# A change to a kernel

A Trainium2 kernel in raw Bass. Each change is traced through the code before it is run; then its result is given, and at the end why.

## The inputs

The reference program's inputs, by name, type and shape:

~~~text
x: float32 [2048, 256]
adj: int32 [2048, 2048]
L0_gnn_x2: float32 [2048, 256]
L0_gnn_v: float32 [2048, 256]
L1_gnn_in_W: float32 [256, 256]
L1_gnn_in_b: float32 [256]
L1_gnn_out_W: float32 [256, 256]
L1_gnn_out_b: float32 [256]
L1_gnn_r_W: float32 [256, 768]
L1_gnn_r_b: float32 [256]
L1_gnn_z_W: float32 [256, 768]
L1_gnn_z_b: float32 [256]
L1_gnn_h_W: float32 [256, 768]
L1_gnn_h_b: float32 [256]
L1_gnn_o1_W: float32 [256, 256]
L1_gnn_o1_b: float32 [256]
L1_gnn_o2_W: float32 [256, 256]
L1_gnn_o2_b: float32 [256]
L2_gnn_W_self: float32 [256, 256]
L2_gnn_b_self: float32 [256]
L2_gnn_W_nb: float32 [256, 256]
L2_gnn_b_nb: float32 [256]
L2_gnn_W_comb: float32 [512, 256]
L2_gnn_b_comb: float32 [256]
L3_gnn_WQ: float32 [256, 256]
L3_gnn_WK: float32 [256, 256]
L3_gnn_WV: float32 [256, 256]
L3_gnn_we: float32 [1, 32]
L3_gnn_be: float32 [1]
~~~

## The kernel

This version passes the check below. Parts that the changes do not touch are left out, as marked.

~~~python
from contextlib import ExitStack
import concourse.bass as bass
from concourse import mybir
ALU = mybir.AluOpType
ACT = mybir.ActivationFunctionType
F32 = mybir.dt.float32
F16 = mybir.dt.float16
BF16 = mybir.dt.bfloat16
I32 = mybir.dt.int32
AX_X = mybir.AxisListType.X
P = 128
N = 2048
D = 256
H = 8
HD = D // H
NT = N // P
DC = D // P
CW = 512
NC = N // CW
STEPS = 5
GATES = 3
EPS = 1e-5
BIG = 2.0 ** 100
STATE_SCALE = 1024.0
def split_halves(nc, eng, hi, lo, src, scale, hi_done):
    nc.vector.tensor_scalar(hi, src, scale, None, ALU.mult).then_inc(hi_done[0], 1)
    hi_done[1] += 1
    eng.wait_ge(hi_done[0], hi_done[1])
    return nc.vector.scalar_tensor_tensor(lo, src, scale, hi, ALU.mult, ALU.subtract)
HG = P // HD
def stack_head(queue, h, stack, hi, lo, order, done):
    fc, r = divmod(h, HG)
    for g, half in enumerate(order):
        queue.dma_start(stack[g * HD:(g + 1) * HD, h, :],
                        (hi, lo)[half][r * HD:(r + 1) * HD, fc, :]).then_inc(done, 16)
    return 16 * len(order)
Q_ORDER = (0, 0, 1, 1)
K_ORDER = (0, 1, 0, 1)
def masked_attention(nc, name, qs, ks, vs, X, adj_in, adj, hard, scale, out_scale, score_bias,
                     hot=None, stacks=(), x_rows=None):
    adj_tiles = adj.rearrange("(t p) n -> t p n", p=P)
    PAIRS = NT // 2
    UNITS = 2 * H
    LAST = PAIRS - 1
    TW = 1024 if hard else 512
    TC = N // TW
    SC = 2
    SW = N // SC
    NB = 4
    CREDIT = 2 * SC * H
    BANKS = [0, 1] if hard else [0, 1, 2, 0, 1, 2, 0, 2]
    EARLY = 2 if hard else 3
    OB = 2 if hard else 1
    low = -2.0 ** 60 if hard else -BIG
    PT = F16 if hard else F32
    with ExitStack() as ctx:
        def sb(n, shape, dt):
            return ctx.enter_context(nc.sbuf_tensor(name + n, shape, dt))
        def sem(n):
            return ctx.enter_context(nc.semaphore(name + n))
        mask = sb("mask", [P, 2, N], F32)
        S = sb("S", [P, NB, N], F32)
        pt_hi = sb("pt_hi", [P, 2, N], F16)
        pt_lo = None if hard else sb("pt_lo", [P, 2, N], F16)
        mn = sb("mn", [P, NB, SC], F32)
        sums = sb("sums", [P, 2, H], F32)
# ... lines 67 to 72 stand in the diff
        ps_O = ctx.enter_context(nc.psum_tensor(name + "psO", [P, OB, H, 2 * HD], F32))
        adj_landed = [sem(f"adj_landed{b}") for b in range(2)]
        adj_used = sem("adj_used")
        scores_ready = sem("scores_ready")
        masked = sem("masked")
# ... lines 78 to 84 stand in the diff
        o_used = sem("o_used")
        ident_ready = sem("ident_ready")
        unbiased = sem("unbiased") if hard else None
        first_mask = sem("first_mask")
        stack_landed = [sem(f"stack_landed{h}") for h in range(1, H)] if stacks else []
        x_landed = sem("x_landed")
        passed_dve = sem("passed_dve")
        passed_pool = sem("passed_pool")
        tail = sem("tail")
        block = ctx.enter_context(nc.Block())
        def spot(i, j):
            return UNITS * i + j, j, j % H, 2 * i + j // H
        def bank(b, c):
# ... lines 98 to 103 stand in the diff
            prologue()
            slot(0, 0)
            slot(0, 1)
            with eng.Fori(0, LAST) as i:
                for j in range(2, UNITS + 2):
                    slot(i, j)
            for j in range(2, UNITS + 2):
                slot(LAST, j)
        def previous(i, j, n):
            return not isinstance(i, int) or 0 <= UNITS * i + j - n < UNITS * PAIRS
        @block.sync
        def _(sp):
            if stacks:
                for h in range(1, H):
                    for stack in stacks:
                        stack_head(sp, h, *stack, stack_landed[h - 1])
            if x_rows is not None:
                for landed in stack_landed:
                    sp.wait_ge(landed, 16 * 4 * len(stacks))
                sp.dma_start(X[:], x_rows).then_inc(x_landed, 16)
            with sp.Fori(1, PAIRS) as i:
                for b in range(2):
                    sp.wait_ge(adj_used, 2 * i + b - 1)
                    sp.dma_start(adj_in[:, b, :],
                                 adj_tiles[bass.ds(2 * i + b, 1)].rearrange("o p n -> (o p) n")
                                 ).then_inc(adj_landed[b], 16)
        @block.gpsimd
        def _(pool):
            pool.memset(ident[:], 0.0).then_inc(ident_ready, 1)
# ... lines 133 to 159 stand in the diff
                u, b, h, q = spot(i, j)
                if stacks and 0 < j < H and chunks[0] == 0 and (not isinstance(i, int) or i == 0):
                    pe.wait_ge(stack_landed[h - 1], 16 * 4 * len(stacks))
                for c in chunks:
                    pe.wait_ge(masked, CREDIT - SC + SC * u + c + 1)
                    for k in range(SW // CW):
                        col = c * SW + k * CW
                        last = nc.tensor.matmul(ps_S[:, c, k * CW:(k + 1) * CW],
                                                qs[:, h, bass.ds(q * P, P)] if not isinstance(q, int)
                                                else qs[:, h, q * P:(q + 1) * P],
                                                ks[:, h, col:col + CW], start=True, stop=True)
                    last.then_inc(scores_ready, 1)
            def flip(i, j, c):
                u, b, h, q = spot(i, j)
# ... lines 174 to 183 stand in the diff
                last.then_inc(transposed, 1)
            def weigh(i, j):
                u, b, h, q = spot(i, j)
                if hard:
# ... lines 188 to 194 stand in the diff
                for t in range(NT):
                    for half in halves:
                        last = nc.tensor.matmul(ps_O[:, (j // H) % OB, h, :], half[:, b % 2, t * P:(t + 1) * P],
                                                vs[:, t, h, :], start=(t == 0 and half is pt_hi),
                                                stop=(t == NT - 1 and half is halves[-1]))
                last.then_inc(pv_done, 1)
            def slot(i, j):
                if valid(i, j):
                    for c in range(EARLY):
                        flip(i, j, c)
                if valid(i, j + 2):
                    scores(i, j + 2, [1])
                if previous(i, j, 1):
                    weigh(i, j - 1)
                if valid(i, j):
                    for c in range(EARLY, TC):
                        flip(i, j, c)
                if valid(i, j + 3):
                    scores(i, j + 3, [0])
            def prologue():
                pe.sem_inc(transposed, NB * TC)
                pe.sem_inc(pv_done, 2)
                pe.wait_ge(ident_ready, 2)
                for j in range(2):
                    scores(0, j, [0, 1])
                scores(0, 2, [0])
            run(pe, prologue, slot)
        @block.scalar
        def _(act):
            def exponent(i, j):
                u, b, h, q = spot(i, j)
                at = b % NB
                act.wait_ge(masked, CREDIT + SC * (u + 1))
                if hard:
                    act.wait_ge(transposed, TC * (u + 1))
                    nc.scalar.activation(hot[:, at, :], S[:, at, :], ACT.Exp, bias=mn[:, at, 1:2],
                                         scale=-1.0).then_inc(probs_ready, 1)
                else:
                    nc.scalar.activation(S[:, at, :], S[:, at, :], ACT.Exp, bias=mn[:, at, 1:2], scale=-1.0,
                                         accum_out=sums[:, (j // H) % 2, h:h + 1]).then_inc(probs_ready, 1)
            def high(i, j, c):
                u, b, h, q = spot(i, j)
                act.wait_ge(transposed, NB * TC + TC * u + c + 1)
                if c == 0:
# ... lines 239 to 244 stand in the diff
                nc.scalar.activation(o_low[:, (j // H) % 2, :, :], ps_O[:, (j // H) % OB, :, HD:2 * HD], ACT.Copy
                                     ).then_inc(olow_ready, 1)
            def slot(i, j):
# ... lines 248 to 253 stand in the diff
                    high(i, j, 0 if hard else TC - 1)
                if previous(i, j, 1) and (j - 1) % H == H - 1:
                    low_out(i, j - 1)
            def prologue():
# ... lines 258 to 263 stand in the diff
        def _(dve):
            def mask_chunk(i, j, c):
                u, b, h, q = spot(i, j)
                if h == 0 and c == 0:
                    dve.wait_ge(adj_used, q + 1)
                if c == 0:
                    if hard:
                        dve.wait_ge(probs_ready, u + 1)
                    else:
                        dve.wait_ge(transposed, TC * (u + 1))
                if c:
                    dve.wait_ge(masked, CREDIT + SC * u + c)
                dve.wait_ge(scores_ready, SC * u + c + 1)
                dve.sem_inc(passed_dve, 1)
                cols = slice(c * SW, (c + 1) * SW)
                nc.vector.tensor_tensor_reduce(S[:, b % NB, cols], ps_S[:, c, :], mask[:, (j // H) % 2, cols], -scale,
                                               mn[:, b % NB, 0:1] if c else -scale * low / 2 if hard else 3.0e38,
                                               ALU.add, ALU.min, accum_out=mn[:, b % NB, c:c + 1]).then_inc(masked, 1)
            def take_half(i, j):
                u, b, h, q = spot(i, j)
                dve.wait_ge(transposed, NB * TC + TC * (u + 1))
                dve.wait_ge(pv_done, u + 1)
                nc.vector.tensor_copy(pt_hi[:, b % 2, TW:2 * TW], ps_T[:, bank(b, 1)[0], :]).then_inc(half_read[1], 1)
            def low_half(i, j, c):
                u, b, h, q = spot(i, j)
                cols = slice(c * TW, (c + 1) * TW)
                dve.wait_ge(hi_ready, TC * u + c + 1)
                nc.vector.tensor_tensor(pt_lo[:, b % 2, cols], ps_T[:, bank(b, c)[0], :], pt_hi[:, b % 2, cols],
                                        ALU.subtract).then_inc(banks_used, 1)
            def add_halves(i, j):
                u, b, h, q = spot(i, j)
                at = (j // H) % 2
                dve.wait_ge(olow_ready, q + 1)
                nc.vector.tensor_tensor(o_sum[:, at], ps_O[:, (j // H) % OB, :, 0:HD], o_low[:, at], ALU.add
                                        ).then_inc(o_used, 1)
                if not hard:
                    nc.vector.reciprocal(rinv[:, at, :], sums[:, at, :]).then_inc(tail, 1)
            def normalise(i, j):
                u, b, h, q = spot(i, j)
                at = (j // H) % 2
                dve.wait_ge(tail, 2 * q + 1)
                dve.wait_ge(o_used, OB + q + 1)
                nc.vector.tensor_tensor(o_sum[:, at], o_sum[:, at],
                                        rinv[:, at, :].rearrange("p (h o) -> p h o", o=1).broadcast_to([P, H, HD]),
                                        ALU.mult).then_inc(tail, 1)
            def add_to_x(i, j):
                u, b, h, q = spot(i, j)
                at = (j // H) % 2
                if hard:
                    dve.wait_ge(o_used, OB + q + 1)
                else:
                    dve.wait_ge(tail, 2 * q + 2)
                if x_rows is not None:
                    dve.wait_ge(x_landed, 16)
                xq = X[:, q, :] if isinstance(q, int) else X[:, bass.ds(q, 1), :].rearrange("p o d -> p (o d)")
                nc.vector.scalar_tensor_tensor(xq, o_sum[:, at].rearrange("p h d -> p (h d)"), out_scale, xq,
                                               ALU.mult, ALU.add)
            def slot(i, j):
                ending = previous(i, j, 2) and (j - 2) % H == H - 1
                if valid(i, j + 2):
                    mask_chunk(i, j + 2, 0)
# ... lines 325 to 331 stand in the diff
                if ending and not hard:
                    normalise(i, j - 2)
                if valid(i, j + 2):
                    mask_chunk(i, j + 2, 1)
                if not hard and valid(i, j):
                    low_half(i, j, 2)
                    low_half(i, j, 3)
                if ending:
                    add_to_x(i, j - 2)
            def prologue():
                dve.sem_inc(masked, CREDIT)
# ... lines 343 to 349 stand in the diff
                    first.then_inc(unbiased, 1)
                    dve.wait_ge(unbiased, 1)
                    first = nc.vector.tensor_scalar(mask[:, 0, :], mask[:, 0, :], score_bias, None, ALU.add)
                first.then_inc(first_mask, 1)
                dve.wait_ge(first_mask, 1)
                for j in range(2):
                    for c in range(SC):
                        mask_chunk(0, j, c)
            run(dve, prologue, slot)
def layer_norm(nc, name, X, ident=None, XT=None, halves=None, saved=None, beside=None, update=None):
    SAVES = 4
    PART = NT // SAVES
    with ExitStack() as ctx:
        def sb(n, shape, dt):
            return ctx.enter_context(nc.sbuf_tensor(name + n, shape, dt))
        def sem(n):
            return ctx.enter_context(nc.semaphore(name + n))
        stats = sb("stats", [P, NT, 6], F32)
        mean_var = sb("mean_var", [P, NT, 2], F32)
        eps = sb("eps", [P, 1], F32)
        std = sb("std", [P, NT], F32)
        rstd = sb("rstd", [P, NT], F32)
        if update is not None:
            jobs, func, bias, YT = update
            ps_y = ctx.enter_context(nc.psum_tensor(name + "ps_y", [P, 4, CW], F32))
            ps_back = ctx.enter_context(nc.psum_tensor(name + "ps_back", [P, 2, 2, D], F32))
            y_made = sem("y_made")
            y_ready = sem("y_ready")
            y_back = sem("y_back")
            x_updated = sem("x_updated")
        stats_done = sem("stats_done")
        moments_done = sem("moments_done")
        std_done = sem("std_done")
        rstd_done = sem("rstd_done")
        eps_done = sem("eps_done")
        normed = sem("normed")
        if XT is not None:
            ps = ctx.enter_context(nc.psum_tensor(name + "ps", [P, 2, CW], F32))
            flipped = sem("flipped")
            read = sem("read")
            hi_done = sem("hi_done")
        if saved is not None:
            written = sem("written")
        block = ctx.enter_context(nc.Block())
        groups = [(fc, c) for c in range(NC) for fc in range(DC)]
        @block.sync
        def _(sp):
            if beside is not None:
                beside.load(sp)
            if saved is not None:
                for k in range(SAVES):
                    tiles = slice(k * PART, (k + 1) * PART)
                    sp.wait_ge(normed, (k + 1) * PART)
                    sp.dma_start(saved[:, tiles, :], X[:, tiles, :]).then_inc(written, 16)
                sp.wait_ge(written, 16 * SAVES)
        @block.tensor
        def _(pe):
            def back(c):
                for n in range(2 * c, 2 * c + 2):
                    pe.wait_ge(y_ready, DC * (c + 1))
                    if n >= 2:
                        pe.wait_ge(x_updated, n - 1)
                    for k in range(2):
                        t = 2 * n + k
                        for fc in range(DC):
                            last = nc.tensor.transpose(ps_back[:, n % 2, k, fc * P:(fc + 1) * P],
                                                       YT[:, fc, t * P:(t + 1) * P], ident[:])
                    last.then_inc(y_back, 1)
            if update is not None:
                for c in range(NC):
                    for oc in range(DC):
                        n = c * DC + oc
                        if n >= 4:
                            pe.wait_ge(y_ready, n - 3)
                        for k, (W, src) in enumerate(jobs):
                            for kc in range(DC):
                                last = nc.tensor.matmul(ps_y[:, n % 4, :], W[:, kc, oc * P:(oc + 1) * P],
                                                        src[:, kc, c * CW:(c + 1) * CW], start=(k == 0 and kc == 0),
                                                        stop=(k == len(jobs) - 1 and kc == DC - 1))
                        last.then_inc(y_made, 1)
                    if c >= 1:
                        back(c - 1)
                back(NC - 1)
            if XT is not None:
                for n, (fc, c) in enumerate(groups):
# ... lines 435 to 437 left out
                    for k in range(CW // P):
                        last = nc.tensor.transpose(ps[:, n % 2, k * P:(k + 1) * P],
                                                   X[:, c * (CW // P) + k, fc * P:(fc + 1) * P], ident[:])
                    last.then_inc(flipped, 1)
# ... lines 442 to 444 left out
        def _(act):
            if update is not None:
                for n in range(NC * DC):
                    c, oc = divmod(n, DC)
# ... lines 449 to 454 left out
            if XT is not None:
                for n, (fc, c) in enumerate(groups):
                    act.wait_ge(flipped, n + 1)
                    nc.scalar.activation(XT[:, fc, c * CW:(c + 1) * CW], ps[:, n % 2, :], ACT.Copy
# ... lines 459 to 462 left out
        def _(dve):
# ... lines 464 to 468 left out
            for n in range(NT // 2):
                pair = slice(2 * n, 2 * n + 2)
                if update is not None:
                    dve.wait_ge(y_back, n + 1)
                    nc.vector.tensor_tensor(X[:, pair, :], ps_back[:, n % 2], X[:, pair, :], ALU.add
# ... lines 474 to 485 left out
            for t in range(NT):
                nc.vector.tensor_scalar(X[:, t, :], X[:, t, :], mean_var[:, t, 0:1], rstd[:, t:t + 1],
                                        ALU.subtract, ALU.mult).then_inc(normed, 1)
            if halves is not None:
                dve.wait_ge(normed, NT)
                nc.vector.tensor_scalar(halves[:, :, 0, :], X[:, :, :], STATE_SCALE, None, ALU.mult
                                        ).then_inc(hi_done, 1)
                dve.wait_ge(hi_done, 1)
                nc.vector.scalar_tensor_tensor(halves[:, :, 1, :], X[:, :, :], STATE_SCALE, halves[:, :, 0, :],
                                               ALU.mult, ALU.subtract)
            if beside is not None:
                beside.degree_parts(dve)
class GatedWeights:
    EACH = GATES * D // 2
    def __init__(self, nc, ctx, ins, G, cparts, gate_bias, sel):
        def sb(n, shape, dt):
            return ctx.enter_context(nc.sbuf_tensor("gw_" + n, shape, dt))
        def sem(n):
            return ctx.enter_context(nc.semaphore("gw_" + n))
        self.nc, self.ins, self.G, self.cparts, self.gate_bias, self.sel = nc, ins, G, cparts, gate_bias, sel
        self.W = [sb("W0", [P, DC, D], F32), sb("W1", [P, DC, D], F32)]
        self.part = sb("part", [P, 2 * DC, GATES, D], F32)
# ... lines 508 to 511 left out
        self.ps = ctx.enter_context(nc.psum_tensor("gw_ps", [P, 2, 2, CW], F32))
        self.psc = ctx.enter_context(nc.psum_tensor("gw_psc", [6, 2, CW], F32))
# ... lines 514 to 520 left out
    def load(self, sp):
# ... lines 522 to 526 left out
        for g, n in enumerate("rzh"):
            w = ins[n + "WT"]
            sp.dma_start(self.part[:, :, g, :], w[0:2 * D, :].rearrange("(c p) f -> p c f", p=P)
# ... lines 530 to 533 left out
    def products(self, pe):
        nc, EACH = self.nc, self.EACH
        pflat = self.part[:].rearrange("p c g f -> p c (g f)")
        pe.wait_ge(self.landed, 16 * self.loads)
        pe.wait_ge(self.chain, 2)
        for half in range(2):
            for s in range(2):
                for kc in range(DC):
                    last = nc.tensor.matmul(self.psc[:, half, 0:EACH], self.bcol[:, s, kc, :],
                                            pflat[:, s * DC + kc, half * EACH:(half + 1) * EACH],
                                            start=(s == 0 and kc == 0), stop=(s == 1 and kc == DC - 1))
        last.then_inc(self.cmade, 1)
        for n in range(2 * DC):
            s, fc = divmod(n, DC)
            if n >= 2:
                pe.wait_ge(self.taken, n - 1)
            for half in range(2):
                for kc in range(DC):
                    last = nc.tensor.matmul(self.ps[:, n % 2, half, 0:EACH], self.W[s][:, kc, fc * P:(fc + 1) * P],
                                            pflat[:, s * DC + kc, half * EACH:(half + 1) * EACH],
                                            start=(kc == 0), stop=(kc == DC - 1))
            last.then_inc(self.made, 1)
    def copies(self, act):
        Gflat = self.G[:].rearrange("p c g f -> p c (g f)")
        for n in range(2 * DC):
            act.wait_ge(self.made, n + 1)
            self.nc.scalar.activation(Gflat[:, n, :].rearrange("p (a e) -> p a e", a=2),
                                      self.ps[:, n % 2, :, 0:self.EACH], ACT.Copy).then_inc(self.taken, 1)
# ... lines 562 to 574 left out
    def degree_parts(self, dve):
# ... lines 576 to 579 left out
        link(nc.vector.tensor_tensor(c_all[:], c_all[:], piece[:, 0, :], ALU.subtract))
        link(nc.vector.tensor_copy(piece[:, 1, :], c_all[:]))
        link(nc.vector.tensor_tensor(piece[:, 2, :], c_all[:], piece[:, 1, :], ALU.subtract))
        link(nc.vector.tensor_scalar(c_all[:], piece[:, 0, :], sel[:, 0:1], None, ALU.mult))
        for k in (1, 2):
            link(nc.vector.scalar_tensor_tensor(c_all[:], piece[:, k, :], sel[:, k:k + 1], c_all[:],
                                                ALU.mult, ALU.add))
        nc.vector.tensor_copy(self.cparts[:], c_all[:])
def soft_inputs(nc, xT, x2T, v, adj, adj_in, ks_stack, qs_stack, vs, in_scale):
    with ExitStack() as ctx:
        def sb(n, shape, dt):
            return ctx.enter_context(nc.sbuf_tensor("si_" + n, shape, dt))
        def sem(n):
            return ctx.enter_context(nc.semaphore("si_" + n))
        raw = [sb(f"raw{n}", [P, DC, N], F32) for n in range(2)]
        raw_v = sb("raw_v", [P, NT * H, HD], F32)
        landed = [[sem(f"landed{n}_{fc}") for fc in range(DC)] for n in range(2)]
        v_landed = sem("v_landed")
        adj_landed = sem("adj_landed")
# ... lines 599 to 604 left out
        def _(sp):
# ... lines 606 to 608 left out
            sp.dma_start(raw_v[:].rearrange("p (t h) d -> p t (h d)", h=H),
# ... lines 610 to 614 left out
            for b in range(2):
                sp.dma_start(adj_in[:, b, :], adj[b * P:(b + 1) * P, :]).then_inc(adj_landed, 16)
            sp.wait_ge(stacked, total)
            sp.wait_ge(adj_landed, 32)
# ... lines 619 to 628 left out
def build_adjacency(nc, adj, stage, A, AT, halves, kept, deg_rows, ident16):
    TPC = CW // P
    GROUP = P // NC
    TBANKS = 3
    with ExitStack() as ctx:
        row_sum = ctx.enter_context(nc.sbuf_tensor("ba_row_sum", [P, NT], F32))
        row_cols = ctx.enter_context(nc.sbuf_tensor("ba_row_cols", [P, NT, P], F16))
        ones_cols = ctx.enter_context(nc.sbuf_tensor("ba_ones_cols", [P, NC, P], F16))
        ps_T = ctx.enter_context(nc.psum_tensor("ba_ps", [P, TBANKS, 8 * P], F16))
        ps_deg = ctx.enter_context(nc.psum_tensor("ba_deg", [P, CW], F32))
# ... lines 639 to 654 left out
        def _(act):
            for t in range(NT):
                act.wait_ge(landed[t % 2], 16 * (t // 2 + 1))
                nc.scalar.activation(A[:, t, :], stage[:, t % 2, :], ACT.Copy, accum_out=row_sum[:, t:t + 1]
                                     ).then_inc(cast, 1)
        @block.tensor
        def _(pe):
            pe.wait_ge(cols_ready, 1)
            for t in range(NT):
                pe.wait_ge(cast, t + 1)
                for g in range(2):
# ... lines 666 to 668 left out
                    for k in range(8):
                        last = nc.tensor.transpose(ps_T[:, n % TBANKS, k * P:(k + 1) * P],
                                                   A[:, t, (8 * g + k) * P:(8 * g + k + 1) * P], ident16[:])
                    last.then_inc(flipped, 1)
# ... lines 673 to 683 left out
                for c in range(NC):
                    last = nc.tensor.matmul(ps_deg[:], ones_cols[:, c, :], A[:, t, c * CW:(c + 1) * CW],
                                            start=(t == 0 and c == 0), stop=(t == NT - 1 and c == NC - 1))
            last.then_inc(summed, 1)
        @block.vector
        def _(dve):
# ... lines 690 to 695 left out
            for t in range(NT):
                at = t // TPC * GROUP
                dve.wait_ge(cast, t + 1)
                nc.vector.tensor_copy(row_cols[:, t, at:at + 3], row_sum[:, t:t + 1].broadcast_to([P, 3])
                                      ).then_inc(cols_ready, 1)
                for g in range(2):
                    n = 2 * t + g
                    dve.wait_ge(flipped, n + 1)
                    nc.vector.tensor_copy(AT[:, 8 * g:8 * g + 8, t * P:(t + 1) * P],
                                          ps_T[:, n % TBANKS, :].rearrange("p (k i) -> p k i", i=P)
# ... lines 706 to 709 left out
def gated_steps(nc, A, AT, ST, halves, G, cparts, deg_rows, gate_bias, ident, work, kept):
    with ExitStack() as ctx:
        def sb(n, shape, dt):
            return ctx.enter_context(nc.sbuf_tensor("gs_" + n, shape, dt))
        def sem(n):
            return ctx.enter_context(nc.semaphore("gs_" + n))
# ... lines 716 to 723 left out
        ps_T = kept[:, DC:2 * DC, :]
# ... lines 725 to 737 left out
        TB = NT // 2
        TC = TB // NC
        LATE = list(range(TB - TC, TB))
        EARLY = list(range(TB - TC))
        READY_TILES = 2 * len(EARLY)
        def steps(eng, chunk):
            for c in range(NC):
                chunk(0, c, c, False, c == NC - 1)
            with eng.Fori(1, STEPS) as s:
                chunk(s, 0, s * NC, True, False)
                with eng.Fori(1, NC - 1) as c:
# ... lines 749 to 752 left out
        def summed_before(s, c, m):
            return kept[:, c * DC + m - DC, :] if isinstance(s, int) and c < 2 and m >= DC else None
        def columns(c):
            return slice(c * CW, (c + 1) * CW) if isinstance(c, int) else bass.ds(c * CW, CW)
        @block.tensor
        def _(pe):
            pe.sem_inc(gate_read, 2)
            pe.sem_inc(gate_ready, 1)
            def flip(s, banks, late):
                for x, b in enumerate(banks):
                    k = turn(s, late, x)
                    pe.wait_ge(lo_done, k + 1)
                    for i in range(2):
                        for fc in range(DC):
                            at, t = (i * DC + fc) * P, 2 * b + i
                            last = nc.tensor.transpose(ps_T[:, b % 2, at:at + P], ST[:, fc, t * P:(t + 1) * P],
                                                       ident[:])
                    last.then_inc(flipped, 1)
            def chunk(s, c, n, first, last_chunk):
# ... lines 772 to 774 left out
                for m in range(MB):
# ... lines 776 to 778 left out
                    for t in range(NT):
# ... lines 780 to 783 left out
                        for half in range(2):
                            last = nc.tensor.matmul(ps_msg[m], halves[:, t, half, fc * P:(fc + 1) * P],
                                                    src[:, t, columns(c)], start=(t == 0 and half == 0),
                                                    stop=(t == NT - 1 and half == 1))
                    last.then_inc(summed, 1)
                for g in range(GATES):
# ... lines 790 to 792 left out
                    for oc in range(DC):
                        k = g * DC + oc
                        pe.wait_ge(gate_read, GB * n + k + 1)
                        pe.sem_inc(passed_pe, 1)
                        out = ps_gate[:, k % 2, :]
                        cols = slice(oc * P, (oc + 1) * P)
                        nc.tensor.matmul(out, cparts[:, g * D + oc * P:g * D + (oc + 1) * P],
                                         deg_rows[:, columns(c)], start=True, stop=False)
                        if g < 2:
                            for kc in range(DC):
                                nc.tensor.matmul(out, G[:, 2 * DC + kc, g, cols], ST[:, kc, columns(c)],
                                                 start=False, stop=False)
                        for m in range(MB):
                            pe.wait_ge(msg_ready, 1 + MB * n + m + 1)
                            last = nc.tensor.matmul(out, G[:, m, g, cols], msg[:, m, :], start=False,
                                                    stop=(g < 2 and m == MB - 1))
                        if g == 2:
                            pe.wait_ge(rs_ready, DC * (n + 1))
                            for kc in range(DC):
                                last = nc.tensor.matmul(out, G[:, 2 * DC + kc, g, cols], r[:, kc, :],
                                                        start=False, stop=(kc == DC - 1))
                        last.then_inc(gate_ready, 1)
            steps(pe, chunk)
        @block.scalar
        def _(act):
            act.sem_inc(msg_ready, 1)
            def high(s, banks, late):
                for x, b in enumerate(banks):
                    act.wait_ge(flipped, turn(s, late, x) + 1)
                    nc.scalar.activation(halves[:, 2 * b:2 * b + 2, 0, :],
                                         ps_T[:, b % 2, :].rearrange("p (k f) -> p k f", k=2), ACT.Copy,
                                         scale=STATE_SCALE).then_inc(hi_done, 1)
            def chunk(s, c, n, first, last_chunk):
                if first:
                    high(s, LATE, True)
                for m in range(MB):
# ... lines 829 to 831 left out
                    else:
                        act.sem_inc(summed, 1)
                    if m == 0:
                        act.wait_ge(gate_ready, 1 + GB * n)
                    nc.scalar.activation(msg[:, m, :], ps_msg[m] if before is None else before, ACT.Copy, scale=1.0 / STATE_SCALE
# ... lines 837 to 848 left out
        def _(dve):
            dve.sem_inc(delta, 1)
            dve.sem_inc(lo_done, 2)
            def low_half(s, banks, late):
                for x, b in enumerate(banks):
                    dve.wait_ge(hi_done, turn(s, late, x) + 1)
                    nc.vector.scalar_tensor_tensor(halves[:, 2 * b:2 * b + 2, 1, :],
                                                   ps_T[:, b % 2, :].rearrange("p (k f) -> p k f", k=2), STATE_SCALE,
                                                   halves[:, 2 * b:2 * b + 2, 0, :], ALU.mult, ALU.subtract
                                                   ).then_inc(lo_done, 1)
            def chunk(s, c, n, first, last_chunk):
                if first:
                    low_half(s, LATE, True)
                st = ST[:, :, columns(c)]
                for oc in range(DC):
                    dve.wait_ge(gate_read, 2 + GB * n + oc + 1)
                    nc.vector.tensor_tensor(r[:, oc, :], r[:, oc, :], ST[:, oc, columns(c)], ALU.mult
                                            ).then_inc(rs_ready, 1)
                if last_chunk:
                    low_half(s, EARLY, False)
                dve.wait_ge(gate_read, 2 + GB * (n + 1))
                nc.vector.tensor_tensor(cand[:], cand[:], st, ALU.subtract).then_inc(delta, 1)
                dve.wait_ge(delta, 1 + 3 * n + 1)
                nc.vector.tensor_tensor(cand[:], cand[:], z, ALU.mult).then_inc(delta, 1)
# ... lines 873 to 875 left out
def feature_matmul(nc, name, YT, jobs, funcs, beside=()):
    func, bias = funcs
    with ExitStack() as ctx:
        ps = ctx.enter_context(nc.psum_tensor(name + "ps", [P, 4, CW], F32))
# ... lines 880 to 892 left out
        def _(pe):
            for n, (c, oc) in enumerate(banks):
                if n >= 4:
                    pe.wait_ge(read, n - 3)
                for k, (W, XT) in enumerate(jobs):
                    for kc in range(DC):
                        last = nc.tensor.matmul(ps[:, n % 4, :], W[:, kc, oc * P:(oc + 1) * P],
                                                XT[:, kc, c * CW:(c + 1) * CW], start=(k == 0 and kc == 0),
                                                stop=(k == len(jobs) - 1 and kc == DC - 1))
                last.then_inc(made, 1)
# ... lines 903 to 908 left out
class MeanWeights:
    def __init__(self, nc, ctx, srcs, Wx, Wa, bias):
        def sb(n, shape, dt):
            return ctx.enter_context(nc.sbuf_tensor("mw_" + n, shape, dt))
# ... lines 913 to 917 left out
        self.ps = ctx.enter_context(nc.psum_tensor("mw_ps", [P, 2, DC, D], F32))
        self.psb = ctx.enter_context(nc.psum_tensor("mw_psb", [P, DC], F32))
# ... lines 920 to 928 left out
    def products(self, pe):
# ... lines 930 to 936 left out
        for oc in range(DC):
            for s in range(2):
                for kc in range(DC):
                    last = nc.tensor.matmul(self.psb[:, oc:oc + 1], C[:, s * DC + kc, oc * P:(oc + 1) * P],
                                            self.b[:, s, kc:kc + 1], start=(s == 0 and kc == 0),
                                            stop=(s == 1 and kc == DC - 1))
        last.then_inc(self.made, 1)
# ... lines 944 to 950 left out
def mean_neighbours(nc, AT, halves, agg, deg_rows, ones16, weights):
    with ExitStack() as ctx:
        rdeg = ctx.enter_context(nc.sbuf_tensor("mn_rdeg", [P, 2, CW], F32))
        top = ctx.enter_context(nc.sbuf_tensor("mn_top", [P, 2, CW], F32))
        ps = ctx.enter_context(nc.psum_tensor("mn_ps", [P, 2, DC, CW], F32))
        ps_deg = ctx.enter_context(nc.psum_tensor("mn_ps_deg", [P, CW], F32))
# ... lines 957 to 966 left out
        def _(pe):
            for c in range(NC):
                cols = slice(c * CW, (c + 1) * CW)
                if c >= 1:
                    pe.wait_ge(chain, 2 * c - 1)
                nc.tensor.matmul(ps_deg[:], ones16[0:1, :], deg_rows[0:1, cols], start=True, stop=True
# ... lines 973 to 975 left out
                for fc in range(DC):
                    for t in range(NT):
                        for half in range(2):
                            last = nc.tensor.matmul(ps[:, c % 2, fc, :], halves[:, t, half, fc * P:(fc + 1) * P],
                                                    AT[:, t, cols], start=(t == 0 and half == 0),
                                                    stop=(t == NT - 1 and half == 1))
                    last.then_inc(made, 1)
# ... lines 983 to 985 left out
        def _(dve):
            for c in range(NC):
                dve.wait_ge(degrees, c + 1)
                nc.vector.tensor_scalar(top[:, c % 2, :], ps_deg[:], 1.0, STATE_SCALE, ALU.max, ALU.mult
# ... lines 990 to 993 left out
                for fc in range(DC):
                    dve.wait_ge(made, DC * c + fc + 1)
                    nc.vector.tensor_tensor(agg[:, fc, c * CW:(c + 1) * CW], ps[:, c % 2, fc, :], rdeg[:, c % 2, :],
                                            ALU.mult).then_inc(read, 1)
                if c == 1:
                    mean_weights.copies(dve)
def hard_inputs(nc, XT, adj, adj_in, WQT, WKT, WVT, we, be, qs, ks, vs, score_bias, q_scale, k_scale, v_scale):
    SCALING = float(HD) ** -0.5
    with ExitStack() as ctx:
        def sb(n, shape, dt):
            return ctx.enter_context(nc.sbuf_tensor("hi_" + n, shape, dt))
        def sem(n):
            return ctx.enter_context(nc.semaphore("hi_" + n))
        W = [sb(f"W{n}", [P, DC, D], F32) for n in range(3)]
        full = [sb(f"full{n}", [P, DC, N], F32) for n in range(2)]
        hi = [sb(f"hi{n}", [P, DC, N], F16) for n in range(2)]
        lo = [sb(f"lo{n}", [P, DC, N], F16) for n in range(2)]
# ... lines 1011 to 1013 left out
        ps = ctx.enter_context(nc.psum_tensor("hi_ps", [P, 4, CW], F32))
        psv = ctx.enter_context(nc.psum_tensor("hi_psv", [P, 2, CW], F32))
# ... lines 1016 to 1027 left out
        EACH = NC * DC
# ... lines 1029 to 1031 left out
        def _(sp):
# ... lines 1033 to 1038 left out
            for b in range(2):
                sp.dma_start(adj_in[:, b, :], adj[b * P:(b + 1) * P, :]).then_inc(stacked, 16)
# ... lines 1041 to 1048 left out
        def _(pe):
            def project(ms):
                for m in ms:
# ... lines 1052 to 1054 left out
                    for kc in range(DC):
                        last = nc.tensor.matmul(ps[:, m % 4, :], W[n][:, kc, oc * P:(oc + 1) * P],
                                                XT[:, kc, c * CW:(c + 1) * CW], start=(kc == 0),
                                                stop=(kc == DC - 1))
                    last.then_inc(made, 1)
            def values(ts):
                for t in ts:
                    if t >= 2:
                        pe.wait_ge(vread, t - 1)
                    for kc in range(DC):
                        last = nc.tensor.matmul(psv[:, t % 2, 0:D], XT[:, kc, t * P:(t + 1) * P], W[2][:, kc, :],
                                                start=(kc == 0), stop=(kc == DC - 1))
                    last.then_inc(vmade, 1)
# ... lines 1068 to 1073 left out
        def _(act):
            act.wait_ge(consts, 1)
            for m, (n, oc, c) in enumerate(banks):
                act.wait_ge(made, m + 1)
                cols = slice(c * CW, (c + 1) * CW)
                nc.scalar.activation(full[n][:, oc, cols], ps[:, m % 4, :], ACT.Identity,
# ... lines 1080 to 1082 left out
                nc.scalar.activation(hi[n][:, oc, cols], full[n][:, oc, cols], ACT.Copy).then_inc(high_done, 1)
        @block.vector
        def _(dve):
            def low(ms):
                for m in ms:
                    n, oc, c = banks[m]
                    cols = slice(c * CW, (c + 1) * CW)
                    dve.wait_ge(high_done, m + 1)
                    nc.vector.tensor_tensor(lo[n][:, oc, cols], full[n][:, oc, cols], hi[n][:, oc, cols],
                                            ALU.subtract).then_inc(halves_done, 1)
            def values(ts):
                for t in ts:
                    dve.wait_ge(vmade, t + 1)
                    pv = psv[:, t % 2, 0:D].rearrange("p (h d) -> p h d", h=H)
# ... lines 1097 to 1100 left out
            nc.vector.tensor_scalar(score_bias[:], be_raw[:], q_scale * k_scale, None, ALU.mult)
            nc.vector.tensor_scalar(we_col[:, 1:2], we_col[:, 0:1], k_scale, None, ALU.mult).then_inc(consts, 1)
            low(range(EACH))
            values(range(V_FIRST))
            low(range(EACH, 2 * EACH))
# ... lines 1106 to 1115 left out
def resnorm_kernel(nc, ins, out, spill):
    rows = "(t p) d -> p t d"
    ctx = ExitStack()
    with ctx:
        def sb(scope, name, shape, dt):
            return scope.enter_context(nc.sbuf_tensor(name, shape, dt))
# ... lines 1122 to 1130 left out
        G = sb(ctx, "G", [P, 3 * DC, GATES, D], F32)
        side = G[:].rearrange("p c g f -> p (c g f)")[:, 0:DC * N]
# ... lines 1133 to 1138 left out
        with ExitStack() as att:
            qs = sb(att, "qs0", [P, H, N], F16)
            ks = sb(att, "ks0", [P, H, N], F16)
            vs = sb(att, "vs0", [P, NT, H, 2 * HD], F16)
            adj_in = sb(att, "adj_in0", [P, 2, N], I32)
# ... lines 1144 to 1146 left out
            soft_inputs(nc, ins["xT"], ins["x2T"], ins["L0_gnn_v"], ins["adj"], adj_in, *stacks, vs, IN_SCALE)
            masked_attention(nc, "a0_", qs, ks, vs, X, adj_in, ins["adj"], False,
                             float(HD) ** -0.5 / IN_SCALE ** 2, 1.0 / IN_SCALE, None, stacks=stacks,
                             x_rows=ins["x"].rearrange(rows, p=P))
        with ExitStack() as graph:
            AT = sb(graph, "AT", [P, NT, N], F16)
            halves = sb(graph, "halves", [P, NT, 2, D], F16)
            ST = sb(graph, "ST", [P, DC, N], F32)
            deg_rows = sb(graph, "deg_rows", [6, N], F16)
# ... lines 1156 to 1158 left out
            with ExitStack() as propagation:
                A = sb(propagation, "A", [P, NT, N], F16)
                kept = propagation.enter_context(nc.psum_tensor("kept", [P, 2 * DC, CW], F32))
# ... lines 1162 to 1164 left out
            with ExitStack() as read_out:
# ... lines 1166 to 1168 left out
                HT = sb(read_out, "HT", [P, DC, N], F32)
# ... lines 1170 to 1175 left out
            with ExitStack() as mean:
                agg = sb(mean, "agg", [P, DC, N], F32)
                YT = sb(mean, "YT", [P, DC, N], F32)
# ... lines 1179 to 1184 left out
                XT = side.rearrange("p (c n) -> p c n", c=DC)
                layer_norm(nc, "n2_", X, ident, XT, update=([(Wx, ST), (Wa, agg)], ACT.Relu, mb, YT))
        Q_SCALE, K_SCALE, V_SCALE = 64.0, 256.0, 64.0
        with ExitStack() as att:
            qs = sb(att, "qs3", [P, H, N], F16)
            ks = sb(att, "ks3", [P, H, N], F16)
            vs = sb(att, "vs3", [P, NT, H, 2 * HD], F16)
            score_bias = sb(att, "score_bias", [P, 1], F32)
            adj_in = sb(att, "adj_in3", [P, 2, N], I32)
            hard_inputs(nc, XT, ins["adj"], adj_in, ins["WQT"], ins["WKT"], ins["WVT"], ins["L3_gnn_we"],
                        ins["L3_gnn_be"], qs, ks, vs, score_bias, Q_SCALE, K_SCALE, V_SCALE)
            masked_attention(nc, "a3_", qs, ks, vs, X, adj_in, ins["adj"], True, 2.0 ** 66, 1.0 / (V_SCALE * H),
# ... lines 1197 to 1229 left out
~~~

## The check

Each version is built for the chip and then run in the instruction-level simulator with its race detector on. The run must end, and the outputs must be finite and agree with the reference within bounds. A version can fail by a data race, a semaphore race, a deadlock, NaN or inf, wrong values, a read of memory that it has not written, or a refusal by the build. The simulator fills memory that was never written with NaN and refuses most reads of bytes that still belong to an earlier tile.

## Change 1, to the kernel above

~~~diff
--- before.py
+++ after.py
@@ -67,6 +67,7 @@
         rinv = sb("rinv", [P, 2, H], F32)
         o_low = sb("o_low", [P, 2, H, HD], F32)
         o_sum = sb("o_sum", [P, 2, H, HD], F32)
+        pt_full = None if hard else sb("pt_full", [P, 2, TW], F32)
         ident = sb("ident", [P, P], PT)
         ps_S = ctx.enter_context(nc.psum_tensor(name + "psS", [P, SC, SW], F32))
         ps_T = ctx.enter_context(nc.psum_tensor(name + "psT", [P, max(BANKS) + 1, TW], PT))
@@ -78,7 +79,9 @@
         probs_ready = sem("probs_ready")
         transposed = sem("transposed")
         hi_ready = sem("hi_ready")
+        first_used = sem("first_used")
         banks_used = sem("banks_used")
+        pool_low = sem("pool_low")
         half_read = [sem(f"half_read{c}") for c in range(2)]
         pv_done = sem("pv_done")
         olow_ready = sem("olow_ready")
@@ -98,6 +101,17 @@
             n = (TC * b + c) % len(BANKS)
             back = next(d for d in range(1, len(BANKS) + 1) if BANKS[(n - d) % len(BANKS)] == BANKS[n])
             return BANKS[n], back
+        def bank_free(pe, i, j, c):
+            u, b = spot(i, j)[:2]
+            back = bank(b, c)[1]
+            if hard:
+                pe.wait_ge(half_read[c], u + 1)
+                return
+            units, user = divmod(c - back, TC)
+            if user == 0:
+                pe.wait_ge(first_used, 2 + u + units + 1)
+            else:
+                pe.wait_ge(banks_used, (TC - 1) * (2 + u + units) + user)
         def valid(i, j):
             return not isinstance(i, int) or UNITS * i + j < UNITS * PAIRS
         def run(eng, prologue, slot):
@@ -133,27 +147,58 @@
             pool.wait_ge(ident_ready, 1)
             pool.affine_select(out=ident[:], in_=ident[:], compare_op=ALU.not_equal, fill=1.0, base=0,
                                pattern=[[-1, P]], channel_multiplier=1).then_inc(ident_ready, 1)
-            def make_mask(i, b):
-                if not isinstance(i, int):
-                    pool.wait_ge(adj_landed[b], 16 * i)
-                pool.wait_ge(masked, CREDIT + SC * H * (2 * i + b - 1))
-                pool.sem_inc(passed_pool, 1)
-                if hard:
+            if hard:
+                def make_mask(i, b):
+                    if not isinstance(i, int):
+                        pool.wait_ge(adj_landed[b], 16 * i)
+                    pool.wait_ge(masked, CREDIT + SC * H * (2 * i + b - 1))
+                    pool.sem_inc(passed_pool, 1)
                     nc.gpsimd.tensor_scalar(mask[:, b, :], adj_in[:, b, :], 0.0, low, ALU.is_le, ALU.mult
                                             ).then_inc(unbiased, 1)
                     pool.wait_ge(unbiased, 2 * i + b + 1)
                     pool.sem_inc(passed_pool, 1)
                     nc.gpsimd.tensor_scalar(mask[:, b, :], mask[:, b, :], score_bias, None, ALU.add
                                             ).then_inc(adj_used, 1)
-                else:
-                    nc.gpsimd.tensor_scalar(mask[:, b, :], adj_in[:, b, :], 0.0, low, ALU.is_le, ALU.mult
-                                            ).then_inc(adj_used, 1)
-            pool.wait_ge(first_mask, 1)
-            pool.sem_inc(adj_used, 1)
-            make_mask(0, 1)
-            with pool.Fori(1, PAIRS) as i:
-                for b in range(2):
-                    make_mask(i, b)
+                pool.wait_ge(first_mask, 1)
+                pool.sem_inc(adj_used, 1)
+                make_mask(0, 1)
+                with pool.Fori(1, PAIRS) as i:
+                    for b in range(2):
+                        make_mask(i, b)
+            else:
+                MW = N // H
+                def low_first(i, j):
+                    u, b, h, q = spot(i, j)
+                    pool.wait_ge(first_used, 2 + u + 1)
+                    nc.gpsimd.tensor_tensor(pt_lo[:, b % 2, 0:TW], pt_full[:, b % 2, :], pt_hi[:, b % 2, 0:TW],
+                                            ALU.subtract).then_inc(pool_low, 1)
+                def mask_part(i, j):
+                    u, b, h, q = spot(i, j)
+                    at = (j // H + 1) % 2
+                    cols = slice(h * MW, (h + 1) * MW)
+                    if h == 0:
+                        if at == 0:
+                            pool.wait_ge(adj_landed[0], 16 * (i + 1))
+                        elif not isinstance(i, int):
+                            pool.wait_ge(adj_landed[1], 16 * i)
+                        pool.wait_ge(masked, CREDIT + SC * H * q)
+                        pool.sem_inc(passed_pool, 1)
+                    part = nc.gpsimd.tensor_scalar(mask[:, at, cols], adj_in[:, at, cols], 0.0, low, ALU.is_le,
+                                                   ALU.mult)
+                    if h == H - 1:
+                        part.then_inc(adj_used, 1)
+                def pair(i, last):
+                    for j in range(UNITS):
+                        low_first(i, j)
+                        if not (last and j >= H):
+                            mask_part(i, j)
+                pool.sem_inc(pool_low, 2)
+                pool.wait_ge(first_mask, 1)
+                pool.sem_inc(adj_used, 1)
+                pair(0, False)
+                with pool.Fori(1, LAST) as i:
+                    pair(i, False)
+                pair(LAST, True)
         @block.tensor
         def _(pe):
             def scores(i, j, chunks):
@@ -174,10 +219,7 @@
                 src = hot[:, b % NB, :] if hard else S[:, b % NB, :]
                 at, back = bank(b, c)
                 pe.wait_ge(probs_ready, (NB if hard else 0) + u + 1)
-                if hard:
-                    pe.wait_ge(half_read[c], u + 1)
-                else:
-                    pe.wait_ge(banks_used, len(BANKS) + TC * u + c + 1 - back)
+                bank_free(pe, i, j, c)
                 for k in range(TW // P):
                     last = nc.tensor.transpose(ps_T[:, at, k * P:(k + 1) * P],
                                                src[:, c * TW + k * P:c * TW + (k + 1) * P], ident[:])
@@ -188,7 +230,8 @@
                     for c in range(TC):
                         pe.wait_ge(half_read[c], u + 2)
                 else:
-                    pe.wait_ge(banks_used, len(BANKS) + TC * (u + 1))
+                    pe.wait_ge(banks_used, (TC - 1) * (2 + u + 1))
+                    pe.wait_ge(pool_low, 2 + u + 1)
                 if h == 0:
                     pe.wait_ge(o_used, q + 1)
                 halves = [pt_hi] if hard else [pt_hi, pt_lo]
@@ -239,6 +282,10 @@
                     act.wait_ge(pv_done, u + 1)
                 nc.scalar.activation(pt_hi[:, b % 2, c * TW:(c + 1) * TW], ps_T[:, bank(b, c)[0], :], ACT.Copy
                                      ).then_inc(half_read[c] if hard else hi_ready, 1)
+            def copy_first(i, j):
+                u, b, h, q = spot(i, j)
+                act.wait_ge(pool_low, u + 1)
+                nc.scalar.activation(pt_full[:, b % 2, :], ps_T[:, bank(b, 0)[0], :], ACT.Copy).then_inc(first_used, 1)
             def low_out(i, j):
                 u, b, h, q = spot(i, j)
                 act.wait_ge(pv_done, 2 + u + 1)
@@ -248,6 +295,8 @@
                 if not hard and valid(i, j):
                     for c in range(TC - 1):
                         high(i, j, c)
+                        if c == 0:
+                            copy_first(i, j)
                 if valid(i, j + 1):
                     exponent(i, j + 1)
                 if valid(i, j):
@@ -258,6 +307,8 @@
                 if hard:
                     act.sem_inc(half_read[0], 1)
                     act.sem_inc(probs_ready, NB)
+                else:
+                    act.sem_inc(first_used, 2)
                 exponent(0, 0)
             run(act, prologue, slot)
         @block.vector
@@ -325,7 +376,6 @@
                 if ending:
                     add_halves(i, j - 2)
                 if not hard and valid(i, j):
-                    low_half(i, j, 0)
                     low_half(i, j, 1)
                 if hard and valid(i, j):
                     take_half(i, j)
@@ -343,7 +393,7 @@
                 if hard:
                     dve.sem_inc(half_read[1], 1)
                 else:
-                    dve.sem_inc(banks_used, len(BANKS))
+                    dve.sem_inc(banks_used, 2 * (TC - 1))
                 dve.sem_inc(o_used, OB)
                 first = nc.vector.tensor_scalar(mask[:, 0, :], adj_in[:, 0, :], 0.0, low, ALU.is_le, ALU.mult)
                 if hard:
~~~

### Trace

**Step 1. The diff, hunk by hunk.**
- Buffers: adds `pt_full` [P, 2, 512] F32 for the soft pass (4 KiB per partition).
- Semaphores: `first_used`, `pool_low`.
- `bank_free`: replaces PE's single `banks_used` wait by `first_used` (user 0) or `banks_used` (users 1..3).
- Pool: hard keeps its old loop. Soft gets `low_first`, which writes `pt_lo[.., 0:TW]`, and `mask_part`, which writes `mask` in 8 column parts and increments `adj_used` on part 7. `pool_low` starts at 2.
- PE: `flip` calls `bank_free`; `weigh` waits `banks_used` and `pool_low`.
- ACT: `copy_first` from `ps_T` to `pt_full`, called after `high(i, j, 0)`; `first_used` starts at 2.
- DVE: `low_half(i, j, 0)` removed; `banks_used` starts at 6 instead of 8.

**Step 2. Bank counts, soft pass.** TC=4 and BANKS=[0,1,2,0,1,2,0,2]. Even units use banks 0,1,2,0 with back 2,5,3,3. Odd units use 1,2,0,2 with back 3,3,3,2.
- Even units: c=0 gives divmod(-2,4)=(-1,2); c=1 gives (-1,0); c=2 gives (-1,3); c=3 gives (0,0).
- Odd units: (-1,1), (-1,2), (-1,3), (0,1).

Each names the previous user of the same bank. `low_half` of unit v, part k (1..3), brings `banks_used` to 6+3v+k, and the wait is 3*(2+v)+k: equal. `copy_first` of v brings `first_used` to 3+v, and the wait is 2+v+1: equal. At u=0, c=0 needs 5 of 6 and c=1 needs 2 of 2. The counts are right.

**Step 3. Do the new buffers have reuse waits?** `copy_first(u)` waits `pool_low >= u+1`, which is `low_first(u-2)` finished (2+(u-2)+1), so `pt_full`'s two slots are safe. `low_first(u)` waits `first_used >= u+3`. That increment sits on an ACT instruction issued behind `high(u,0)`, and the Trainium skill states that ScalarE's queue is strict FIFO. The `pt_hi` part is therefore written. The `pv_done >= u+1` wait printed ahead of the `pt_hi` write covers `weigh(u-2)`'s read of `pt_lo`. `weigh(u)` needs `banks_used >= 3(u+3)` and `pool_low >= u+3`, both exact.

**Step 4. Operand legality.** `low_first` reads `pt_full` and `pt_hi` and writes `pt_lo`, all SBUF. The PSUM read stays on ACT, which respects the rule that GpSimd cannot touch PSUM. PE's reuse of the bank waits for `copy_first`, so ACT and PE do not meet in it.

**Step 5. When does the next mask become ready?** `mask_part(i, j)` with j<8 writes part h=j of tile 2i+1, and only h=7 increments `adj_used`. In `pair(0, False)` Pool runs `low_first(0,0)`, part 0, and so on to `low_first(0,7)`, part 7. Tile 1 is therefore announced (`adj_used` 1→2) only after `low_first(0,7)`, which waits `first_used >= 2+7+1 = 10`.

**Step 6. Who needs tile 1, and where in program order?** DVE `slot(0,6)` begins with `mask_chunk(i, j+2, 0)`, unit 8, where h=0, q=1: `dve.wait_ge(adj_used, q + 1)`, that is 2. `low_half(0,6,1)`, `mask_chunk(0,8,1)` and `low_half(0,6,2..3)` stand behind it on the same queue. Question: can `first_used` reach 10 before DVE passes?

**Step 7. Following the chain.**
- `first_used`=10 needs `copy_first` of unit 7, behind ACT's `high(0,7,0)`, which waits `transposed >= 16+28+1 = 45`. That is PE's `flip` of unit 7, c=0.
- That flip calls `bank_free`: the unit is odd, c=0, back 3, (units, user)=(-1,1), so the wait is `banks_used >= 3*(2+7-1)+1 = 25`.
- `banks_used` after units 0..5 is 6+18 = 24. The 25th is `low_half` of unit 6, c=1.
- That instruction is in DVE `slot(0,6)`, behind the wait of step 6.

The cycle closes: DVE waits for Pool's part 7, Pool for ACT's `copy_first(7)`, ACT for PE's `flip(7,0)`, and PE for DVE's `low_half(6,1)`.

**Step 8. Could another increment break it?** `adj_used` has the initial 1 from Pool and the h=7 parts only. `banks_used` is incremented by DVE only: the initial 6 and parts 1..3. The printed DVE slot puts `mask_chunk(.., 0)` first, and the diff's context shows `low_half(i, j, 1)` after `add_halves`; the removed `low_half(i, j, 0)` also stood there. `valid(0,8)` holds, and the loop form with i=0, j=6 runs the same sequence. Previously Pool's `make_mask(0, 1)` followed `first_mask` directly, without depending on unit 7.

**Step 9. Does anything stop it earlier?** In slots 0..5 DVE masks units 2..7 of tile 0, with h≠0, so `adj_used` is not waited on. The units 0 and 1 wait needs `adj_used >= 1`, met by Pool after `first_mask`; DVE increments `first_mask` before `mask_chunk(0,0,0)`. PE's prologue needs scores credits only. Units 0..5 flow, and unit 6's flips need `banks_used` 23 (c=0, user 2 of unit 5), `first_used` 8 and `banks_used` 24, all reachable.

**Step 10. Tile 15's landing wait.** Pool's loop is `Fori(1, LAST)`, with `pair(LAST, True)` outside it and i=7 a Python int. For j=0, at=1, `elif not isinstance(i, int)` is false, so no wait on `adj_landed[1] >= 112` is made. The sync queue loads tile 15 into `adj_in[:, 1]` after `adj_used >= 14`, and only Pool waited on that semaphore. The read of tile 15 is unordered with the DMA: a data race, but at unit 112, far beyond unit 8.

**Step 11. Remaining places.** Tile 2i+2's wait, `16 * (i + 1)`, matches the sync loop. The mask reuse wait, `CREDIT + 16*q`, covers tile q-1's last reader. The hard branch keeps its body and its waits.

**Step 12. Weighing.** Two faults stand. The missing wait for tile 15 would be a race, but execution should not reach it. The four-engine cycle at units 6, 7 and 8 does not depend on timing, because every wait in it has a single source. The forecast is a deadlock in the first attention pass.

Verdict before the run: it deadlocks (chance of passing: 2 in 100).

### Result

The version deadlocked.

~~~text
DeadlockException: Deadlock detected!
simulate(): machine quiescent with 8 timeline(s) still parked — deadlock:
  Core 0: PL waits for ACT, ACT waits for PE, PE waits for DVE, DVE waits for PL.
  The program has branches, so an instruction said to be still to come may never run.
  Core 0: PL is stuck at I-252 (TensorTensor, kernel.py:173): a0_first_used (Sem118) is 9 and must be >= 10. ACT I-2933 (Activation, kernel.py:288) adds 1 on each pass of its loop, and ACT is stuck in that loop at I-3075; 29 more instructions would add to it.
  Core 0: ACT is stuck at I-3075 (EventSemaphore, just before kernel.py:283): a0_transposed (Sem116) is 44 and must be >= 45. PE I-571 (Matmult, kernel.py:224) adds 1 on each pass of its loop, and PE is stuck in that loop at I-11801; 119 more instructions would add to it.
  Core 0: PE is stuck at I-11801 (FusedRegOps, just before kernel.py:212): a0_masked (Sem114) is 48 and must be >= 49. DVE I-12043 (ISA, kernel.py:330) adds 1 on each pass of its loop, and DVE is stuck in that loop at I-11868; 55 more instructions would add to it.
  Core 0: DVE is stuck at I-11868 (FusedRegOps, just before kernel.py:330): a0_adj_used (Sem112) is 1 and must be >= 2. PL I-253 (TensorScalarPtr, kernel.py:186) would add 1, but comes 1 instruction after I-252, where PL is stuck; 4 more instructions would add to it.
  ... the rest is left out
~~~

## Trying a fix

Steps 5 to 7 found the cycle: Pool at `a0_first_used` 9 of 10, DVE at `a0_adj_used` 1 of 2. PE stops earlier than step 7 says: `masked` 48 of 49 is `scores` of unit 9. Part 7 must precede `low_first` of unit 7; step 10's wait must be supplied.

~~~diff
--- before.py
+++ after.py
@@ -180,5 +180,5 @@
                         if at == 0:
                             pool.wait_ge(adj_landed[0], 16 * (i + 1))
-                        elif not isinstance(i, int):
+                        elif not isinstance(i, int) or i > 0:
                             pool.wait_ge(adj_landed[1], 16 * i)
                         pool.wait_ge(masked, CREDIT + SC * H * q)
@@ -190,7 +190,7 @@
                 def pair(i, last):
                     for j in range(UNITS):
-                        low_first(i, j)
                         if not (last and j >= H):
                             mask_part(i, j)
+                        low_first(i, j)
                 pool.sem_inc(pool_low, 2)
                 pool.wait_ge(first_mask, 1)
~~~

Part 7 now stands behind `low_first` of unit 6, whose `flip` needs `banks_used` 23, from DVE's slot 5, and lies before PE's `scores` of unit 9. Part 0 adds only `masked` 48 before unit 8, also from slot 5. Tile 15 waits for 112, which seven loads supply. No count or space changes. The remaining risk is a fault in left-out lines, or a race that the early stop hid. Chance of passing: 85 in 100.

The patched version passed the check.

The run confirms that both edits together end the deadlock and leave no reported fault; neither was tested alone, and the patched version was not run on a chip. It cures the fault and keeps the split work on Pool, but each `low_first` in a mask slot now stands behind that mask part. "adds only `masked` 48" is false: before unit 8, part 0 also waits `adj_landed[0]` for 16.

## Why change 1 failed

The deciding rule comes from the code: each wait has its missing increment behind the next engine's parked wait, in program order. Before the change, `make_mask` for a tile waited for its `adj_in` rows and for the masking of the tile two before it, and for no unit of the tile in between. A chip would hang on the same semaphores (not run there).

The second fault's rule: a DMA's bytes may be read only once the DMA is known complete, here by a wait for its completion count, whether the index is a loop register or a Python int.

The trace in hindsight. The forecast was right. Steps 5 and 6 decided it, with `first_used` 10 and `adj_used` 2.

- Step 7, "PE for DVE's `low_half(6,1)`": PE parks before that wait, as the try says. The `banks_used` shortfall, 24 against 25, is real but lies behind it.
- Step 9, "PE's prologue needs scores credits only": `pe.wait_ge(ident_ready, 2)` stands there too, and `scores` waits on `stack_landed` for heads 1 and 2. From unit 1 on, its `masked` waits (33 and up) need DVE's real mask chunks beyond the initial 32. All of these are met.
- Step 9's list for unit 6's flips leaves out `first_used` 9 for c=3, which `copy_first` of unit 6 itself supplies.

The result settles that units 0 to 5 flow and that unit 6's four flips and its first copy ran; its low halves on DVE did not. Step 10's race on tile 15 was not reached in the failing run; the patched version lacks it, since `or i > 0` restores the wait on 16*7 = 112.

To carry over. When one in-order queue interleaves per-unit work with the parts of a next-tile buffer, compute which unit's completion the last part waits for. Compare it with the first unit whose masking or score look-ahead needs that buffer, counting every wait ahead of it on each engine.
